# Input-phase ScalarE ordering and the cross-chunk carry scan of the SSM + MoE kernel

A Trainium2 kernel in raw Bass, reviewed for correctness before it was run.

## The reference

~~~python
import numpy as np
import jax
import jax.numpy as jnp
def _softmax(x, axis=-1):
    return jax.nn.softmax(x, axis=axis)
def _gelu(x):
    return jax.nn.gelu(x, approximate=True)
def _silu(x):
    return jax.nn.silu(x)
def _sigmoid(x):
    return jax.nn.sigmoid(x)
def _layernorm(x, axis=-1, eps=1e-05):
    m = jnp.mean(x, axis=axis, keepdims=True)
    v = jnp.var(x, axis=axis, keepdims=True)
    return (x - m) / jnp.sqrt(v + eps)
def _scatter_add(tgt, idx, src, axis=0):
    return tgt.at[idx].add(src)
def _segment_sum(src, seg, n):
    return jax.ops.segment_sum(src, seg, n)
kernel_name = 'mk_seq_preln_d1_jaxref_r4_2e23f5'
def setup_inputs(seed: int=0):
    np.random.seed(seed)
    _w = jnp.asarray
    def _L0_attn_setup():
        import jax, jax.numpy as jnp
        import numpy as np
        B, T, D_MODEL, D_STATE = (8, 512, 256, 64)
        key = jax.random.key(seed)
        ks = jax.random.split(key, 10)
        def lecun(k, shape):
            fan_in = shape[0]
            return jax.random.normal(k, shape, dtype=jnp.float32) / jnp.sqrt(jnp.float32(fan_in))
        return {'x': jax.random.normal(ks[0], (B, T, D_MODEL), dtype=jnp.float32), 'W_in': lecun(ks[1], (D_MODEL, D_STATE)), 'b_in': jnp.zeros((D_STATE,), dtype=jnp.float32), 'W_gate': lecun(ks[2], (D_MODEL, D_MODEL)), 'b_gate': jnp.zeros((D_MODEL,), dtype=jnp.float32), 'W_out': lecun(ks[3], (D_MODEL, D_MODEL)), 'b_out': jnp.zeros((D_MODEL,), dtype=jnp.float32), 'A': lecun(ks[4], (D_STATE, D_STATE)) * 0.1, 'Bm': lecun(ks[5], (D_STATE, D_STATE)), 'C': lecun(ks[6], (D_MODEL, D_STATE)), 'D': lecun(ks[7], (D_MODEL, D_STATE))}
    _L0_attn_in = _L0_attn_setup()
    def _L0_ffn_setup():
        import jax, jax.numpy as jnp
        import numpy as np
        B, T, D, E = (4, 256, 256, 8)
        HD = 4 * D
        key = jax.random.key(seed)
        k1, k2, k3, k4 = jax.random.split(key, 4)
        std = 0.5 * D ** (-0.5)
        bound = 3.0 ** 0.5 * std
        x = jax.random.normal(k1, (B, T, D), dtype=jnp.float32)
        router_w = jax.random.normal(k2, (E, D), dtype=jnp.float32) * 0.02
        expert_fc = jax.random.uniform(k3, (E, D, HD), dtype=jnp.float32, minval=-bound, maxval=bound)
        expert_proj = jax.random.normal(k4, (E, D, HD), dtype=jnp.float32) * 0.02
        return {'x': x, 'router_w': router_w, 'expert_fc': expert_fc, 'expert_proj': expert_proj}
    _L0_ffn_in = _L0_ffn_setup()
    _d = {'L0_attn_x': _L0_attn_in['x'], 'L0_attn_W_in': _L0_attn_in['W_in'], 'L0_attn_b_in': _L0_attn_in['b_in'], 'L0_attn_W_gate': _L0_attn_in['W_gate'], 'L0_attn_b_gate': _L0_attn_in['b_gate'], 'L0_attn_W_out': _L0_attn_in['W_out'], 'L0_attn_b_out': _L0_attn_in['b_out'], 'L0_attn_A': _L0_attn_in['A'], 'L0_attn_Bm': _L0_attn_in['Bm'], 'L0_attn_C': _L0_attn_in['C'], 'L0_attn_D': _L0_attn_in['D'], 'L0_ffn_router_w': _L0_ffn_in['router_w'], 'L0_ffn_expert_fc': _L0_ffn_in['expert_fc'], 'L0_ffn_expert_proj': _L0_ffn_in['expert_proj']}
    _x0 = _d['L0_attn_x']
    _d['L0_attn_x'] = jax.random.normal(jax.random.fold_in(jax.random.key(seed), 1), (2, 2048, 256), dtype=_x0.dtype)
    del _x0
    return _d
def reference(L0_attn_x, L0_attn_W_in, L0_attn_b_in, L0_attn_W_gate, L0_attn_b_gate, L0_attn_W_out, L0_attn_b_out, L0_attn_A, L0_attn_Bm, L0_attn_C, L0_attn_D, L0_ffn_router_w, L0_ffn_expert_fc, L0_ffn_expert_proj):
    def _L0_attn_ref(x, W_in, b_in, W_gate, b_gate, W_out, b_out, A, Bm, C, D):
        import jax, jax.numpy as jnp
        import numpy as np
        B, T, D_MODEL, D_STATE = (8, 512, 256, 64)
        u = x @ W_in + b_in
        gate = jax.nn.sigmoid(x @ W_gate + b_gate)
        u_t_first = jnp.swapaxes(u, 0, 1)
        h0 = jnp.zeros((x.shape[0], A.shape[0]), dtype=x.dtype)
        def step(h, u_t):
            h = h @ A + u_t @ Bm
            return (h, h)
        _, hs = jax.lax.scan(step, h0, u_t_first)
        hs = jnp.swapaxes(hs, 0, 1)
        y = jnp.einsum('btn,dn->btd', hs, C) + jnp.einsum('btn,dn->btd', u, D)
        y = y * gate
        return y @ W_out + b_out
    def _L0_ffn_ref(x, router_w, expert_fc, expert_proj):
        import jax, jax.numpy as jnp
        import numpy as np
        B, T, D, E = (4, 256, 256, 8)
        HD = 4 * D
        logits = jnp.einsum('btd,ed->bte', x, router_w)
        probs = jax.nn.softmax(logits, axis=-1)
        expert_ids = jnp.argmax(probs, axis=-1)
        mask = jax.nn.one_hot(expert_ids, E, dtype=x.dtype)
        h = jnp.einsum('btd,edh->ebth', x, expert_fc)
        h = jnp.square(jax.nn.relu(h))
        out_e = jnp.einsum('ebth,edh->ebtd', h, expert_proj)
        output = jnp.einsum('ebtd,bte->btd', out_e, mask)
        return output
    x = L0_attn_x
    x = x + _L0_attn_ref(_layernorm(x, axis=-1), L0_attn_W_in, L0_attn_b_in, L0_attn_W_gate, L0_attn_b_gate, L0_attn_W_out, L0_attn_b_out, L0_attn_A, L0_attn_Bm, L0_attn_C, L0_attn_D)
    x = x + _L0_ffn_ref(_layernorm(x, axis=-1), L0_ffn_router_w, L0_ffn_expert_fc, L0_ffn_expert_proj)
    return x
_drawn_inputs = setup_inputs
def setup_inputs(seed=0):
    import zlib
    import numpy as np
    out = dict(_drawn_inputs(seed))
    spreads = {'L0_attn_b_in': (0.0, 0.1), 'L0_attn_b_gate': (0.0, 0.324), 'L0_attn_b_out': (0.0, 0.1)}
    factors = {}
    for name, (base, spread) in spreads.items():
        noise = np.random.default_rng([zlib.crc32(name.encode()), seed]).standard_normal(out[name].shape)
        drawn = base * np.exp(spread * noise) if base else spread * noise
        out[name] = jnp.asarray(drawn.astype(out[name].dtype))
    for name, factor in factors.items():
        out[name] = (out[name] * factor).astype(out[name].dtype)
    return out
~~~

## The kernel before

This version passed the check below.

Parts that the change does not touch are left out, as marked.

~~~python
from contextlib import ExitStack
import concourse.bass as bass
from concourse import mybir
ALU = mybir.AluOpType
ACT = mybir.ActivationFunctionType
F32 = mybir.dt.float32
F32R = mybir.dt.float32r
I32 = mybir.dt.int32
U32 = mybir.dt.uint32
AX_X = mybir.AxisListType.X
P = 128
def ssm_moe_kernel(nc, x, w_in, b_in, w_gate, b_gate, w_out, b_out, a_mat, ab_t, b_mat, c_t, d_t,
                   router_t, fc, proj, out):
    NB, T, D = x.shape
    S = a_mat.shape[0]
    NE = router_t.shape[1]
    HD = fc.shape[3]
    KC = D // P
    HC = HD // P
    NJ = P
    L = T // NJ
    NR = NB * L
    NTOK = NB * T
    BC = NB * NJ
    ROW = D + 2
    TT = 2 * P
    NT = NTOK // TT + NE - 1
    NSLOT = 2 * (NT + 2)
    WC = KC * HD + HC * D
    EPS = 1e-5
    assert NB == 2 and KC == 2 and S == 64 and L == 16 and HC == 8 and NE == 8 and BC == TT
    x_rows = x.rearrange("b (j i) d -> j b i d", i=L)
    scratch = nc.dram_tensor("x1_rows", (NTOK + 1, ROW), F32, kind="Internal").ap()
    scratch_rows = scratch[0:NTOK, :].rearrange("(b j i) w -> j b i w", b=NB, i=L)
    with ExitStack() as ctx:
        def sem(name):
            return ctx.enter_context(nc.semaphore(name))
        def allocator(stack):
            def sb(name, shape, dt=F32):
                return stack.enter_context(nc.sbuf_tensor(name, shape, dt))
# ... lines 41 to 46 left out
        wl0 = sb("wl0", [P, WC], F32R)
        ident = sb("ident", [P, P])
        ones = sb("ones", [P, P])
        tri = sb("tri", [P, P])
# ... lines 51 to 85 left out
        sb = allocator(mixer)
        hu = sb("hu", [P, L, BC])
        xn = sb("xn", [P, 2, NB, D])
        xt_h = sb("xt_h", [P, 2, KC, BC], F32R)
        xt_l = sb("xt_l", [P, 2, KC, BC], F32R)
        x2t = sb("x2t", [P, 2, KC, BC])
        u_rows = sb("u_rows", [S, 2, BC])
        yg = sb("yg", [P, 2, KC, BC])
        w_in_s = sb("w_in_s", [P, KC, 2 * S])
        w_in_h = sb("w_in_h", [P, KC, 2 * S], F32R)
# ... lines 96 to 110 left out
        pow_t = sb("pow_t", [S, 4, S])
        carry_w = sb("carry_w", [S, 10, S])
        carry_t = sb("carry_t", [S, 5, S])
        chunk_w = sb("chunk_w", [S, L, S])
# ... lines 115 to 121 left out
        rstd = sb("rstd", [P, L, NB])
        sums_t = sb("sums_t", [P, NB, S])
        carry = sb("carry", [S, 2, NB, NJ])
        stats2 = sb("stats2", [P, 2, NB, 6])
        mv2 = sb("mv2", [P, 2, NB, 2])
# ... lines 127 to 136 left out
        bank = [ctx.enter_context(nc.psum_tensor(f"bank{n}", [P, 512], F32)) for n in range(6)]
        bank67 = ctx.enter_context(nc.psum_tensor("bank67", [P, 2, 512], F32))
# ... lines 139 to 160 left out
        s_ecp = sem("s_ecp")
        s_cmm = sem("s_cmm")
        s_ccp = sem("s_ccp")
        s_bias = sem("s_bias")
        s_h = sem("s_h")
# ... lines 166 to 207 left out
        QI = L // 4
        R_COUNT = 15
        NWL = 16 * 13
        HALF = WC // 2
# ... lines 212 to 216 left out
        def _(sp):
# ... lines 218 to 226 left out
            sp.dma_start(w_gate_s[:], w_gate.rearrange("(k p) s -> p k s", p=P)).then_inc(s_wl, 16)
            with nc.allow_non_contiguous_dma(reason="bias vectors"):
                for n in range(2):
                    sp.dma_start(b_in_s[n * S:(n + 1) * S, :],
# ... lines 231 to 241 left out
            for q in range(4):
                sp.wait_ge(s_nm, (q + 1) * QI)
                sp.wait_ge(s_rc, (q + 1) * QI)
                sp.dma_start(scratch_rows[:, :, q * QI:(q + 1) * QI, :],
                             rows[:, :, q * QI:(q + 1) * QI, :]).then_inc(s_st, 16)
            with sp.Fori(0, NE - 1) as e:
                sp.wait_ge(s_wsp, e + 1)
                sp.wait_ge(s_wsd, e + 1)
# ... lines 250 to 254 left out
        def _(pool):
# ... lines 256 to 258 left out
            pool.dma_start(scratch[NTOK:NTOK + 1, :], zero_row[:]).then_inc(s_out, 32)
            pool.affine_select(out=ident[:], in_=ones[:], compare_op=ALU.is_equal, fill=0.0, base=0,
                               pattern=[[-1, P]], channel_multiplier=1).then_inc(s_const, 1)
            pool.wait_ge(s_const, 3)
            pool.tensor_copy(powers[:, L, :], ident[0:S, 0:S]).then_inc(s_const, 1)
            pool.memset(eps_s[:], EPS).then_inc(s_const, 1)
            pool.affine_select(out=tri[:], in_=ones[:], compare_op=ALU.is_gt, fill=0.0, base=0,
                               pattern=[[1, P]], channel_multiplier=-1).then_inc(s_const, 1)
            pool.iota(prefer[:], pattern=[[-1, NE]], base=NE, channel_multiplier=0,
                      allow_small_or_imprecise_dtypes=True).then_inc(s_const, 1)
            pool.iota(lane[:], pattern=[[1, P]], base=0, channel_multiplier=0,
                      allow_small_or_imprecise_dtypes=True).then_inc(s_const, 1)
            pool.iota(token[:], pattern=[[1, L], [T, NB]], base=-NTOK, channel_multiplier=L,
                      allow_small_or_imprecise_dtypes=True).then_inc(s_const, 1)
            pool.wait_ge(s_wl, NWL)
            pool.tensor_scalar(w_in_h[:], w_in_s[:], 1.0, 0.0, ALU.mult, ALU.add).then_inc(s_split, 1)
            pool.tensor_scalar(w_gate_h[:], w_gate_s[:], 1.0, 0.0, ALU.mult, ALU.add).then_inc(s_split, 1)
            pool.wait_ge(s_split, 2)
            pool.tensor_tensor(w_in_l[:], w_in_s[:], w_in_h[:].bitcast(F32), ALU.subtract).then_inc(s_split, 1)
            pool.tensor_tensor(w_gate_l[:], w_gate_s[:], w_gate_h[:].bitcast(F32), ALU.subtract).then_inc(s_split, 1)
            def split_weights(par, nth):
                wait_apart(pool, (s_raw, (nth + 1) * 32))
                for n in range(2):
                    c = slice(n * HALF, (n + 1) * HALF)
                    pool.tensor_scalar(wh[par][:, c], wraw[:, c], 1.0, 0.0, ALU.mult, ALU.add).then_inc(s_wsh, 1)
                pool.wait_ge(s_wsh, (nth + 1) * 2)
                c = slice(HALF, WC)
                pool.tensor_tensor(wl[par][:, c], wraw[:, c], wh[par][:, c].bitcast(F32),
                                   ALU.subtract).then_inc(s_wsp, 1)
            with pool.Fori(0, L) as i:
                pool.wait_ge(s_xn, i + 1)
                for b in range(NB):
                    row = rows[:, b, bass.ds(i, 1), 0:D].rearrange("p o d -> p (o d)")
                    last = pool.tensor_tensor(row, row, b_out_s[:], ALU.add)
                last.then_inc(s_bias, 1)
            split_weights(0, 0)
# ... lines 295 to 304 left out
            def store(t):
                pool.tensor_copy(id_out[:], ids[:, bass.ds(t * 2, 2)]).then_inc(s_odc, 1)
                wait_apart(pool, (s_odc, t + 1), (s_res, t + 2))
                for h in range(2):
                    pool.indirect_dma_start(out[:, :], bass.IndirectOffsetOnAxis(ap=id_out[:, h:h + 1], axis=0),
                                            result[:, h, :], None, bounds_check=NTOK - 1, oob_is_err=False) \
                        .then_inc(s_out, 16)
            fetch(0)
# ... lines 313 to 318 left out
            def run_tiles(first, end):
                with pool.Fori(first, end) as t:
                    pool.wait_ge(s_xe, t + 2)
                    fetch(t + 2)
                    pool.wait_ge(s_out, t * 32 + 32)
                    store(t)
            with pool.Fori(0, NE // 2 - 1) as q:
                for par in range(2):
                    e = q * 2 + par
                    first, end = expert_tiles(e)
                    pool.wait_ge(s_pj, first + 1)
                    split_weights(1 - par, e + 1)
                    run_tiles(first, end)
            first, end = expert_tiles(NE - 2)
            pool.wait_ge(s_pj, first + 1)
            split_weights(1, NE - 1)
            run_tiles(first, end)
            first, end = expert_tiles(NE - 1)
            run_tiles(first, end)
            pool.wait_ge(s_out, end * 32 + 32)
        @block.scalar
        def _(act):
            def copies(n, pairs):
                act.wait_ge(s_pmm, n)
                for dst, src in pairs:
                    last = act.copy(dst, src)
                last.then_inc(s_pcp, 1)
            for n, m in enumerate((1, 2, 4, 8)):
                new = bank[5][0:S, 0:m * S]
                pairs = [(powers[:, L - 2 * m:L - m, :].rearrange("p k s -> p (k s)"), new),
                         (pow_t[:, n, :], bank[2][0:S, 0:S])]
                if m == 8:
                    pairs.append((carry_w[:, 0, :], bank[5][0:S, 0:S]))
                copies(n + 1, pairs)
            copies(5, [(chunk_w[:, 0:8, :].rearrange("p k s -> p (k s)"), bank[0][0:S, :]),
                       (chunk_w[:, 8:16, :].rearrange("p k s -> p (k s)"), bank[1][0:S, :])])
            for r in range(3):
                copies(6 + 2 * r, [(carry_w[:, 3 * r + 1, :], bank[5][0:S, 0:S]),
                                   (carry_t[:, 2 * r, :], bank[2][0:S, 0:S])])
                pairs = [(carry_w[:, 3 * r + 2:3 * r + 4, :].rearrange("p k s -> p (k s)"), bank[5][0:S, 0:2 * S])]
                if r < 2:
                    pairs.append((carry_t[:, 2 * r + 1, :], bank[2][0:S, 0:S]))
                copies(7 + 2 * r, pairs)
            act.wait_ge(s_const, 5)
            act.wait_ge(s_stat, 6)
            act.activation(std[:], var[:], ACT.Sqrt, bias=eps_s[:, 0:1]).then_inc(s_std, 1)
            act.wait_ge(s_wl, NWL)
            def block_a(i, par, free):
                act.wait_ge(s_xt, i + 1)
                if free:
                    act.wait_ge(s_g, i - 1)
                act.copy(xt_h[:, par, :, :].rearrange("p k c -> p (k c)"), bank[par][:, :]).then_inc(s_xth, 1)
                act.wait_ge(s_u, i + 1)
                if free:
                    act.wait_ge(s_e, i - 1)
                act.activation(u_rows[:, par, :], bank[2][0:S, 0:BC], ACT.Identity, bias=b_in_s[0:S, 0:1])
                act.activation(hu[S:2 * S, bass.ds(i, 1), :].rearrange("p o c -> p (o c)"), bank[2][S:2 * S, 0:BC],
                               ACT.Identity, bias=b_in_s[S:2 * S, 0:1]).then_inc(s_us, 1)
                act.wait_ge(s_g, i + 1)
                for m in range(KC):
                    last = act.activation(gate[:, m, bass.ds(i, 1), :].rearrange("p o c -> p (o c)"),
                                          bank[3 + par][:, m * BC:(m + 1) * BC], ACT.Sigmoid,
                                          bias=b_gate_s[:, m:m + 1])
                last.then_inc(s_gs, 1)
            block_a(0, 0, False)
            block_a(1, 1, False)
            with act.Fori(1, L // 2) as q:
                for par in range(2):
                    block_a(q * 2 + par, par, True)
            def block_b(i, par, upto=4 * L):
                if upto == 4 * L or upto < L - 1:
                    act.wait_ge(s_h, i + 1)
                    act.copy(hu[0:S, bass.ds(i + 1, 1), 0:NJ].rearrange("p o c -> p (o c)"),
                             bank[2][0:S, 0:NJ]).then_inc(s_hs0, 1)
                if upto == 4 * L or 1 <= upto < L + 1:
                    act.wait_ge(s_mv, i)
                    if upto >= 3:
                        act.wait_ge(s_rc, i - 2)
                    act.activation(std2[:, 1 - par, :], mv2[:, 1 - par, :, 1], ACT.Sqrt,
                                   bias=eps_s[:, 0:1]).then_inc(s_std2, 1)
                if upto == 4 * L or 3 <= upto < L + 3:
                    act.wait_ge(s_xt2, i - 2)
                    if upto >= 5:
                        act.wait_ge(s_lg, i - 4)
                    act.copy(x2t[:, 1 - par, :, :].rearrange("p k c -> p (k c)"),
                             bank[1 - par][:, :]).then_inc(s_x2s, 1)
            for i in range(6):
                block_b(i, i % 2, i)
            with act.Fori(3, L // 2 - 1) as q:
                for par in range(2):
                    block_b(q * 2 + par, par)
            for i in range(L - 2, L + 3):
                block_b(i, i % 2, i)
            act.wait_ge(s_rt, 2)
            act.activation(prob[:], prob[:], ACT.Exp).then_inc(s_exp, 1)
            def high_x(t):
                act.wait_ge(s_xet, t + 1)
                act.copy(xe_h[:].rearrange("p k c -> p (k c)"), bank[4][:, :]).then_inc(s_xeh, 1)
            act.wait_ge(s_ids, 1)
            high_x(0)
            with act.Fori(0, NE) as e:
                first = act.value_load(bounds[0:1, bass.ds(e, 1)], min_val=0, max_val=NT - 1)
                end = act.value_load(bounds[0:1, bass.ds(e + 1, 1)], min_val=1, max_val=NT)
                with act.Fori(first, end) as t:
                    def square(c):
                        act.wait_ge(s_relu, t * HC + (c + 1))
                        act.activation(hid_h[:, c, :], relu_s[:, c % 4, :], ACT.Square).then_inc(s_sqh, 1)
                    for c in range(HC):
                        act.wait_ge(s_fc, t * HC + (c + 1))
                        if c >= 4:
                            act.wait_ge(s_sqs, t * HC + (c - 3))
                        else:
                            act.wait_ge(s_xel, t + 1)
                        act.activation(relu_s[:, c % 4, :], bank[c % 4][:, 0:TT], ACT.Relu).then_inc(s_relu, 1)
# ... lines 433 to 437 left out
        def _(pe):
            def three_pass(dst, lhs, rhs, start, stop):
                pe.matmul(dst, lhs[1], rhs[0], start=start, stop=False)
                pe.matmul(dst, lhs[0], rhs[1], start=False, stop=False)
                return pe.matmul(dst, lhs[0], rhs[0], start=False, stop=stop)
            def one(dst, lhs, rhs):
                return pe.matmul(dst, lhs, rhs, start=True, stop=True)
            pe.wait_ge(s_ab, 32)
            at, bt = ab_t_s[:, 0:S], ab_t_s[:, S:2 * S]
# ... lines 447 to 457 left out
            for r in range(3):
                b1, b2 = carry_w[:, 3 * r, :], carry_w[:, 3 * r + 1, :]
                t2 = carry_t[:, 2 * r, :]
                if r:
# ... lines 462 to 464 left out
                pe.wait_ge(s_pcp, 6 + 2 * r)
                last = one(bank[5][0:S, 0:2 * S], t2, carry_w[:, 3 * r:3 * r + 2, :].rearrange("p k s -> p (k s)"))
                if r < 2:
                    last = one(bank[2][0:S, 0:S], b2, t2)
# ... lines 469 to 471 left out
            one(bank[3][:, 0:D], ab_t_s[:], c_t_s[:]).then_inc(s_yc, 1)
            def turn(src, par, done):
                for k in range(KC):
                    for b in range(NB):
                        last = pe.transpose(bank[par][:, k * BC + b * NJ:k * BC + (b + 1) * NJ],
                                            src[:, par, b, k * P:(k + 1) * P], ident[:])
                last.then_inc(done, 1)
            def turn_a(i, par, free):
                pe.wait_ge(s_xn, i + 1)
                if free:
                    pe.wait_ge(s_xtl, i - 1)
                turn(xn, par, s_xt)
            def block_a(i, par, nth):
                pe.wait_ge(s_xtl, i + 1)
                xs = lambda k: (xt_h[:, par, k, :], xt_l[:, par, k, :])
                if nth:
                    pe.wait_ge(s_us, i)
                for k in range(KC):
                    last = three_pass(bank[2][:, 0:BC], (w_in_h[:, k, :], w_in_l[:, k, :]), xs(k), k == 0, k == KC - 1)
                last.then_inc(s_u, 1)
                if nth >= 2:
                    pe.wait_ge(s_gs, i - 1)
                for m in range(KC):
                    for k in range(KC):
                        w = (w_gate_h[:, k, m * P:(m + 1) * P], w_gate_l[:, k, m * P:(m + 1) * P])
                        last = three_pass(bank[3 + par][:, m * BC:(m + 1) * BC], w, xs(k), k == 0, k == KC - 1)
                last.then_inc(s_g, 1)
                pe.wait_ge(s_us, i + 1)
                for b in range(NB):
                    last = pe.matmul(bank67[:, b, 0:S], u_rows[:, par, b * NJ:(b + 1) * NJ],
                                     chunk_w[:, bass.ds(i, 1), :].rearrange("p o s -> p (o s)"),
                                     start=(nth == 0), stop=(nth == L - 1))
                last.then_inc(s_e, 1)
            pe.wait_ge(s_split, 4)
            pe.wait_ge(s_pcp, 11)
            turn_a(0, 0, False)
            turn_a(1, 1, False)
            pe.wait_ge(s_ycs, 2)
            block_a(0, 0, 0)
            turn_a(2, 0, True)
            block_a(1, 1, 1)
            with pe.Fori(1, L // 2 - 1) as q:
                for par in range(2):
                    i = q * 2 + par
                    turn_a(i + 1, 1 - par, True)
                    block_a(i, par, 2)
            turn_a(L - 1, 1, True)
            block_a(L - 2, 0, L - 2)
            block_a(L - 1, 1, L - 1)
            pe.wait_ge(s_ecp, 1)
            for b in range(NB):
                last = pe.transpose(bank[0][0:S, b * NJ:(b + 1) * NJ], sums_t[:, b, :], ident[:])
            last.then_inc(s_cmm, 1)
            for r in range(4):
                pe.wait_ge(s_ccp, r + 1)
                dst = bank[1 - r % 2][0:S, 0:BC]
                pe.matmul(dst, ident[0:S, 0:S], carry[:, r % 2, :, :].rearrange("p b j -> p (b j)"),
                          start=True, stop=False)
                dst = dst.rearrange("p (b j) -> p b j", b=NB)
                terms = range(1, 4 if r < 3 else 2)
                for k in terms:
                    far = k * 4 ** r
                    last = pe.matmul(dst[:, :, far:], carry_w[:, 3 * r + k - 1, :],
                                     carry[:, r % 2, :, 0:NJ - far], start=False, stop=(k == terms[-1]))
                last.then_inc(s_cmm, 1)
            def block_b(i, par, upto=4 * L):
                live = lambda lo, hi: upto == 4 * L or lo <= upto < hi
                if live(0, L - 1):
                    if upto == 0:
                        pe.wait_ge(s_ccp, 5)
                    else:
                        pe.wait_ge(s_hs0, i)
                        pe.wait_ge(s_hs1, i)
                    for b, dst in enumerate((bank[2][0:S, 0:NJ], bank67[0:S, 1, 0:NJ])):
                        last = one(dst, step_w[:], hu[:, bass.ds(i, 1), b * NJ:(b + 1) * NJ]
                                   .rearrange("p o c -> p (o c)"))
                    last.then_inc(s_h, 1)
                if live(0, L):
                    if upto == L - 1:
                        pe.wait_ge(s_hs0, i)
                        pe.wait_ge(s_hs1, i)
                    if upto >= 2:
                        pe.wait_ge(s_yg, i - 1)
                    for m in range(KC):
                        last = one(bank[3 + par][:, m * BC:(m + 1) * BC], ycat[:, m * P:(m + 1) * P],
                                   hu[:, bass.ds(i, 1), :].rearrange("p o c -> p (o c)"))
                    last.then_inc(s_y, 1)
                if live(1, L + 1):
                    pe.wait_ge(s_yg, i)
                    if upto >= 2:
                        pe.wait_ge(s_x1, i - 1)
                    for b in range(NB):
                        for m in range(KC):
                            last = pe.matmul(bank[5][:, b * D:(b + 1) * D], yg[:, 1 - par, m, b * NJ:(b + 1) * NJ],
                                             w_out_s[:, m, :], start=(m == 0), stop=(m == KC - 1))
                    last.then_inc(s_o, 1)
                if live(3, L + 3):
                    pe.wait_ge(s_xn2, i - 2)
                    if upto >= 5:
                        pe.wait_ge(s_x2s, i - 4)
                    turn(xn, 1 - par, s_xt2)
                if live(4, L + 4):
                    pe.wait_ge(s_x2s, i - 3)
                    for b in range(NB):
                        for k in range(KC):
                            last = pe.matmul(bank67[:, 0, bass.ds(i * (NB * NE) + (b * NE - 4 * NB * NE), NE)],
                                             x2t[:, par, k, b * NJ:(b + 1) * NJ], router_s[:, k, :],
                                             start=(k == 0), stop=(k == KC - 1))
                    last.then_inc(s_lg, 1)
            pe.wait_ge(s_ycs, 2)
            for i in range(6):
                block_b(i, i % 2, i)
            with pe.Fori(3, L // 2 - 1) as q:
                for par in range(2):
                    block_b(q * 2 + par, par)
# ... lines 587 to 598 left out
            def turn_x(t):
                pe.wait_ge(s_xe, t + 1)
                for k in range(KC):
                    for h in range(2):
                        last = pe.transpose(bank[4][:, k * TT + h * P:k * TT + (h + 1) * P],
                                            xe[:, h, k * P:(k + 1) * P], ident[:])
                last.then_inc(s_xet, 1)
            pe.wait_ge(s_ids, 1)
            pe.sem_inc(s_pj, 1)
            turn_x(0)
            with pe.Fori(0, NE // 2) as q:
                for par in range(2):
                    e = q * 2 + par
                    first = pe.value_load(bounds[0:1, bass.ds(e, 1)], min_val=0, max_val=NT - 1)
                    end = pe.value_load(bounds[0:1, bass.ds(e + 1, 1)], min_val=1, max_val=NT)
                    wait_apart(pe, (s_wsp, e + 1), (s_wsd, e + 1))
                    with pe.Fori(first, end) as t:
                        def hidden(c):
                            if c >= 4:
# ... lines 618 to 643 left out
        def _(dve):
            for q in range(4):
                dve.wait_ge(s_x[q], 16 * NB)
                with dve.Fori(q * QI, (q + 1) * QI) as i:
                    for b in range(NB):
                        last = dve.bn_stats(stats[:, bass.ds(i, 1), b, :].rearrange("p o s -> p (o s)"),
                                            rows[:, b, bass.ds(i, 1), 0:D].rearrange("p o d -> p (o d)"))
                    last.then_inc(s_bn0, 1)
            dve.wait_ge(s_bn0, L)
            dve.tensor_tensor(mean_sum[:], stats[:, :, :, 1], stats[:, :, :, 4], ALU.add).then_inc(s_stat, 1)
            dve.tensor_tensor(mean_dif[:], stats[:, :, :, 1], stats[:, :, :, 4], ALU.subtract).then_inc(s_stat, 1)
            dve.tensor_tensor(var_sum[:], stats[:, :, :, 2], stats[:, :, :, 5], ALU.add).then_inc(s_stat, 1)
            dve.wait_ge(s_stat, 3)
            dve.tensor_scalar(neg_mean[:], mean_sum[:], -0.5, None, ALU.mult).then_inc(s_stat, 1)
# ... lines 658 to 660 left out
            dve.scalar_tensor_tensor(out=var[:], in0=var_sum[:], scalar=1.0 / D, in1=mean_dif[:],
                                     op0=ALU.mult, op1=ALU.add).then_inc(s_stat, 1)
            dve.wait_ge(s_std, 1)
            dve.reciprocal(rstd[:], std[:]).then_inc(s_stat, 1)
            dve.wait_ge(s_yc, 1)
            dve.tensor_copy(ycat[0:S, :], bank[3][0:S, 0:D]).then_inc(s_ycs, 1)
            dve.tensor_tensor(ycat[S:2 * S, :], bank[3][S:2 * S, 0:D], d_t_s[S:2 * S, :], ALU.add).then_inc(s_ycs, 1)
            dve.wait_ge(s_stat, 7)
            def norm1(i, par, free):
                if free:
                    dve.wait_ge(s_xt, i - 1)
                for b in range(NB):
                    last = dve.tensor_scalar(xn[:, par, b, :],
                                             rows[:, b, bass.ds(i, 1), 0:D].rearrange("p o d -> p (o d)"),
                                             neg_mean[:, bass.ds(i, 1), b], rstd[:, bass.ds(i, 1), b],
                                             ALU.add, ALU.mult)
                last.then_inc(s_xn, 1)
            def low1(i, par):
                dve.wait_ge(s_xth, i + 1)
                dve.tensor_tensor(xt_l[:, par, :, :].rearrange("p k c -> p (k c)"), bank[par][:, :],
                                  xt_h[:, par, :, :].rearrange("p k c -> p (k c)").bitcast(F32),
                                  ALU.subtract).then_inc(s_xtl, 1)
            norm1(0, 0, False)
            norm1(1, 1, False)
            low1(0, 0)
            norm1(2, 0, True)
            low1(1, 1)
            with dve.Fori(1, L // 2 - 1) as q:
                for par in range(2):
                    i = q * 2 + par
                    norm1(i + 1, 1 - par, True)
                    low1(i, par)
            norm1(L - 1, 1, True)
            low1(L - 2, 0)
            low1(L - 1, 1)
            dve.memset(hu[0:S, 0, 0:1], 0.0)
            dve.memset(hu[0:S, 0, NJ:NJ + 1], 0.0)
            dve.wait_ge(s_e, L)
            dve.tensor_copy(sums_t[:], bank67[:, :, 0:S]).then_inc(s_ecp, 1)
            dve.wait_ge(s_cmm, 1)
            dve.tensor_copy(carry[:, 0, :, :].rearrange("p b j -> p (b j)"), bank[0][0:S, 0:BC]).then_inc(s_ccp, 1)
            for r in range(4):
                dve.wait_ge(s_cmm, r + 2)
                src = bank[1 - r % 2][0:S, 0:BC]
                if r < 3:
                    dve.tensor_copy(carry[:, 1 - r % 2, :, :].rearrange("p b j -> p (b j)"), src).then_inc(s_ccp, 1)
            dve.tensor_copy(hu[0:S, 0, :].rearrange("p (b j) -> p b j", b=NB)[:, :, 1:NJ],
                            src.rearrange("p (b j) -> p b j", b=NB)[:, :, 0:NJ - 1]).then_inc(s_ccp, 1)
            def low_weights(par, nth):
                dve.wait_ge(s_wsh, nth * 2 + 1)
                dve.tensor_tensor(wl[par][:, 0:HALF], wraw[:, 0:HALF], wh[par][:, 0:HALF].bitcast(F32),
                                  ALU.subtract).then_inc(s_wsd, 1)
            def block_b(i, par, upto=4 * L):
                live = lambda lo, hi: upto == 4 * L or lo <= upto < hi
                if live(0, L - 1):
                    dve.wait_ge(s_h, i + 1)
                    dve.tensor_copy(hu[0:S, bass.ds(i + 1, 1), NJ:BC].rearrange("p o c -> p (o c)"),
                                    bank67[0:S, 1, 0:NJ]).then_inc(s_hs1, 1)
                if live(0, L):
                    dve.wait_ge(s_y, i + 1)
                    if upto >= 2:
                        dve.wait_ge(s_o, i - 1)
                    dve.tensor_tensor(yg[:, par, :, :], bank[3 + par][:, :].rearrange("p (m c) -> p m c", m=KC),
                                      gate[:, :, bass.ds(i, 1), :].rearrange("p m o c -> p m (o c)"),
                                      ALU.mult).then_inc(s_yg, 1)
                if live(2, L + 2):
                    dve.wait_ge(s_std2, i - 1)
                    dve.reciprocal(rows[:, :, bass.ds(i - 2, 1), D + 1].rearrange("p b o -> p (b o)"),
                                   std2[:, par, :]).then_inc(s_rc, 1)
                    dve.wait_ge(s_rc, i - 1)
                    if upto >= 4:
                        dve.wait_ge(s_xt2, i - 3)
                    for b in range(NB):
                        row = rows[:, b, bass.ds(i - 2, 1), :].rearrange("p o w -> p (o w)")
                        last = dve.tensor_scalar(xn[:, par, b, :], row[:, 0:D], row[:, D:D + 1],
                                                 row[:, D + 1:D + 2], ALU.add, ALU.mult)
                    last.then_inc(s_xn2, 1)
                if live(1, L + 1):
                    dve.wait_ge(s_o, i)
                    dve.wait_ge(s_bias, i)
                    x1 = rows[:, :, bass.ds(i - 1, 1), 0:D].rearrange("p b o d -> p b (o d)")
                    dve.tensor_tensor(x1, bank[5][:, :].rearrange("p (b d) -> p b d", b=NB), x1,
                                      ALU.add).then_inc(s_x1, 1)
                    wait_apart(dve, (s_x1, i))
                    for b in range(NB):
# ... lines 746 to 755 left out
            for i in range(6):
                block_b(i, i % 2, i)
                if i == 0:
                    low_weights(0, 0)
            with dve.Fori(3, L // 2 - 1) as q:
                for par in range(2):
                    block_b(q * 2 + par, par)
# ... lines 763 to 778 left out
            dve.wait_ge(s_exp, 1)
            link(dve.tensor_reduce(rsum[:], prob[:], AX_X, ALU.add))
            link(dve.reciprocal(rmax[:], rsum[:]))
            link(dve.tensor_tensor(pick[:], prob[:], over_e(rmax[:]), ALU.mult))
# ... lines 783 to 786 left out
            link(dve.tensor_tensor(onehot[:], pick[:], over_e(rmax[:]), ALU.is_equal))
            src = onehot
            for n, far in enumerate((1, 2, 4, 8, 16)):
                dst = count[1 - n % 2]
                dve.tensor_copy(dst[:, 0:far, :], src[:, 0:far, :])
                link(dve.tensor_tensor(dst[:, far:, :], src[:, far:, :], src[:, 0:NR - far, :], ALU.add))
                src = dst
            assert chain[0] == R_COUNT
            dve.wait_ge(s_cnt, 1)
            link(dve.tensor_scalar(tiles_i[:], bank[1][:, 0:NE], float(TT - 1), None, ALU.add))
            link(dve.tensor_single_scalar(pos_i[:, 0:NE], tiles_i[:], TT.bit_length() - 1, ALU.logical_shift_right))
            link(dve.tensor_scalar(tiles[:], pos_i[:, 0:NE], 1.0, None, ALU.max))
            es = tiles
            for n, far in enumerate((1, 2, 4)):
                dst = ends[n % 2]
                dve.tensor_copy(dst[:, 0:far], es[:, 0:far])
                link(dve.tensor_tensor(dst[:, far:], es[:, far:], es[:, 0:NE - far], ALU.add))
                es = dst
            dve.memset(bounds[:, 0:1], 0)
            dve.tensor_copy(bounds[:, 1:NE + 1], es[:])
            link(dve.tensor_tensor(ends[1][:], es[:], tiles[:], ALU.subtract))
            link(dve.scalar_tensor_tensor(out=base[:], in0=ends[1][:], scalar=float(TT), in1=bank[0][:, 0:NE],
                                          op0=ALU.mult, op1=ALU.add))
            link(dve.tensor_tensor(pick[:], src[:], over_r(base[:]), ALU.add))
            link(dve.tensor_tensor(prob[:], pick[:], onehot[:], ALU.mult))
            link(dve.tensor_reduce(rsum[:], prob[:], AX_X, ALU.add))
            link(dve.tensor_scalar(pos_i[:], rsum[:], -1.0, None, ALU.add))
            dve.tensor_single_scalar(lo_i[:], pos_i[:], P - 1, ALU.bitwise_and)
            link(dve.tensor_single_scalar(hi_i[:], pos_i[:], P.bit_length() - 1, ALU.logical_shift_right))
# ... lines 816 to 826 left out
            dve.wait_ge(s_slot, 1)
            dve.tensor_scalar(ids[:], bank[2][:, 0:NSLOT], float(NTOK), None, ALU.add).then_inc(s_ids, 1)
            def prepare(t):
                dve.wait_ge(s_in, t * 32 + 32)
                dve.tensor_copy(kept[:, bass.ds(t % 2, 1), :, :].rearrange("p o h d -> p (o h) d"),
                                fetched[:, :, 0:D])
                for h in range(2):
                    last = dve.tensor_scalar(xe[:, h, :], fetched[:, h, 0:D], fetched[:, h, D:D + 1],
                                             fetched[:, h, D + 1:D + 2], ALU.add, ALU.mult)
                last.then_inc(s_xe, 1)
            def low_x(t):
# ... lines 838 to 843 left out
            def run_tiles(first, end):
                with dve.Fori(first, end) as t:
                    def low_square(c):
                        dve.wait_ge(s_sqs, t * HC + (c + 1))
# ... lines 848 to 850 left out
                    for c in range(HC):
                        dve.wait_ge(s_relu, t * HC + (c + 1))
                        dve.wait_ge(*((s_sql, t * HC + (c - 3)) if c >= 4 else (s_xel, t + 1)))
                        dve.tensor_tensor(sq_s[:, c % 4, :], relu_s[:, c % 4, :], relu_s[:, c % 4, :],
                                          ALU.mult).then_inc(s_sqs, 1)
# ... lines 856 to 864 left out
                    dve.tensor_tensor(result, bank67[:, :, 0:D],
                                      kept[:, bass.ds(t % 2, 1), :, :].rearrange("p o h d -> p (o h) d"),
                                      ALU.add).then_inc(s_res, 1)
            dve.wait_ge(s_ids, 1)
            dve.sem_inc(s_res, 1)
            prepare(0)
            low_x(0)
            with dve.Fori(0, NE // 2 - 1) as q:
                for par in range(2):
                    e = q * 2 + par
# ... lines 875 to 882 left out
def kernel(**inputs):
    import numpy as _np
    import concourse.bacc as _bacc
    from concourse import mybir as _mybir
    from concourse.bass_utils import run_bass_kernel_spmd as _run
    g = {k: _np.asarray(v) for k, v in inputs.items()}
    fc = g["L0_ffn_expert_fc"]
    pj = g["L0_ffn_expert_proj"]
    ne, d, hd = fc.shape
    lay = {
        "x_in": g["L0_attn_x"],
# ... lines 894 to 907 left out
    }
    nc = _bacc.Bacc("TRN2", target_bir_lowering=False, num_devices=1)
    arrays, args = {}, []
    for name, a in lay.items():
        a = _np.ascontiguousarray(a)
        arrays[f"{name}_dram"] = a
        args.append(nc.dram_tensor(f"{name}_dram", a.shape, _mybir.dt.from_np(a.dtype), kind="ExternalInput").ap())
    nb, t, d = lay["x_in"].shape
    args.append(nc.dram_tensor("out_dram", (nb * t, d), _mybir.dt.float32, kind="ExternalOutput").ap())
    ssm_moe_kernel(nc, *args)
# ... lines 918 to 920 left out
~~~

## The change

In the input phase, ScalarE now copies the next step's transposed activations right after the current step's u rows, ahead of the gate sigmoids, so VectorE and TensorE get their next operand sooner. The carry scan over the 128 chunks is split per batch: each batch keeps its own PSUM bank, and the two chains alternate between TensorE and VectorE. The identity matmul that brought the old carry into PSUM is gone. VectorE copies the unchanged prefix and adds the old carry while it evacuates the rest.

~~~diff
--- before.py
+++ after.py
@@ -362,30 +362,36 @@
             act.wait_ge(s_const, 5)
             act.wait_ge(s_stat, 6)
             act.activation(std[:], var[:], ACT.Sqrt, bias=eps_s[:, 0:1]).then_inc(s_std, 1)
             act.wait_ge(s_wl, NWL)
-            def block_a(i, par, free):
+            def high1(i, par, free):
                 act.wait_ge(s_xt, i + 1)
                 if free:
                     act.wait_ge(s_g, i - 1)
                 act.copy(xt_h[:, par, :, :].rearrange("p k c -> p (k c)"), bank[par][:, :]).then_inc(s_xth, 1)
+            def block_a(i, par, free, more=True):
                 act.wait_ge(s_u, i + 1)
                 if free:
                     act.wait_ge(s_e, i - 1)
                 act.activation(u_rows[:, par, :], bank[2][0:S, 0:BC], ACT.Identity, bias=b_in_s[0:S, 0:1])
                 act.activation(hu[S:2 * S, bass.ds(i, 1), :].rearrange("p o c -> p (o c)"), bank[2][S:2 * S, 0:BC],
                                ACT.Identity, bias=b_in_s[S:2 * S, 0:1]).then_inc(s_us, 1)
+                if more:
+                    high1(i + 1, 1 - par, free or par == 1)
                 act.wait_ge(s_g, i + 1)
                 for m in range(KC):
                     last = act.activation(gate[:, m, bass.ds(i, 1), :].rearrange("p o c -> p (o c)"),
                                           bank[3 + par][:, m * BC:(m + 1) * BC], ACT.Sigmoid,
                                           bias=b_gate_s[:, m:m + 1])
                 last.then_inc(s_gs, 1)
+            high1(0, 0, False)
             block_a(0, 0, False)
             block_a(1, 1, False)
-            with act.Fori(1, L // 2) as q:
+            with act.Fori(1, L // 2 - 1) as q:
                 for par in range(2):
                     block_a(q * 2 + par, par, True)
+            block_a(L - 2, 0, True)
+            block_a(L - 1, 1, True, more=False)
             def block_b(i, par, upto=4 * L):
                 if upto == 4 * L or upto < L - 1:
                     act.wait_ge(s_h, i + 1)
                     act.copy(hu[0:S, bass.ds(i + 1, 1), 0:NJ].rearrange("p o c -> p (o c)"),
@@ -519,27 +525,23 @@
             block_a(L - 2, 0, L - 2)
             block_a(L - 1, 1, L - 1)
             pe.wait_ge(s_ecp, 1)
             for b in range(NB):
-                last = pe.transpose(bank[0][0:S, b * NJ:(b + 1) * NJ], sums_t[:, b, :], ident[:])
-            last.then_inc(s_cmm, 1)
+                pe.transpose(bank[b][0:S, 0:NJ], sums_t[:, b, :], ident[:]).then_inc(s_cmm, 1)
             for r in range(4):
-                pe.wait_ge(s_ccp, r + 1)
-                dst = bank[1 - r % 2][0:S, 0:BC]
-                pe.matmul(dst, ident[0:S, 0:S], carry[:, r % 2, :, :].rearrange("p b j -> p (b j)"),
-                          start=True, stop=False)
-                dst = dst.rearrange("p (b j) -> p b j", b=NB)
                 terms = range(1, 4 if r < 3 else 2)
-                for k in terms:
-                    far = k * 4 ** r
-                    last = pe.matmul(dst[:, :, far:], carry_w[:, 3 * r + k - 1, :],
-                                     carry[:, r % 2, :, 0:NJ - far], start=False, stop=(k == terms[-1]))
-                last.then_inc(s_cmm, 1)
+                for b in range(NB):
+                    pe.wait_ge(s_ccp, r * NB + b + 1)
+                    for k in terms:
+                        far = k * 4 ** r
+                        last = pe.matmul(bank[b][0:S, far:NJ], carry_w[:, 3 * r + k - 1, :],
+                                         carry[:, r % 2, b, 0:NJ - far], start=(k == 1), stop=(k == terms[-1]))
+                    last.then_inc(s_cmm, 1)
             def block_b(i, par, upto=4 * L):
                 live = lambda lo, hi: upto == 4 * L or lo <= upto < hi
                 if live(0, L - 1):
                     if upto == 0:
-                        pe.wait_ge(s_ccp, 5)
+                        pe.wait_ge(s_ccp, 5 * NB)
                     else:
                         pe.wait_ge(s_hs0, i)
                         pe.wait_ge(s_hs1, i)
                     for b, dst in enumerate((bank[2][0:S, 0:NJ], bank67[0:S, 1, 0:NJ])):
@@ -696,17 +698,27 @@
             dve.memset(hu[0:S, 0, 0:1], 0.0)
             dve.memset(hu[0:S, 0, NJ:NJ + 1], 0.0)
             dve.wait_ge(s_e, L)
             dve.tensor_copy(sums_t[:], bank67[:, :, 0:S]).then_inc(s_ecp, 1)
-            dve.wait_ge(s_cmm, 1)
-            dve.tensor_copy(carry[:, 0, :, :].rearrange("p b j -> p (b j)"), bank[0][0:S, 0:BC]).then_inc(s_ccp, 1)
+            for b in range(NB):
+                dve.wait_ge(s_cmm, b + 1)
+                dve.tensor_copy(carry[:, 0, b, :], bank[b][0:S, 0:NJ]).then_inc(s_ccp, 1)
             for r in range(4):
-                dve.wait_ge(s_cmm, r + 2)
-                src = bank[1 - r % 2][0:S, 0:BC]
-                if r < 3:
-                    dve.tensor_copy(carry[:, 1 - r % 2, :, :].rearrange("p b j -> p (b j)"), src).then_inc(s_ccp, 1)
-            dve.tensor_copy(hu[0:S, 0, :].rearrange("p (b j) -> p b j", b=NB)[:, :, 1:NJ],
-                            src.rearrange("p (b j) -> p b j", b=NB)[:, :, 0:NJ - 1]).then_inc(s_ccp, 1)
+                for b in range(NB):
+                    near = carry[:, r % 2, b, :]
+                    far = 4 ** r
+                    dve.wait_ge(s_ccp, r * NB + b + 1)
+                    if r < 3:
+                        dst = carry[:, 1 - r % 2, b, :]
+                        dve.tensor_copy(dst[:, 0:far], near[:, 0:far])
+                    else:
+                        dst = hu[0:S, 0, b * NJ + 1:(b + 1) * NJ]
+                        near = near[:, 0:NJ - 1]
+                        dve.tensor_copy(dst[:, 0:far], near[:, 0:far])
+                    dve.wait_ge(s_cmm, (r + 1) * NB + b + 1)
+                    width = near.shape[1]
+                    dve.tensor_tensor(dst[:, far:width], bank[b][0:S, far:width], near[:, far:width],
+                                      ALU.add).then_inc(s_ccp, 1)
             def low_weights(par, nth):
                 dve.wait_ge(s_wsh, nth * 2 + 1)
                 dve.tensor_tensor(wl[par][:, 0:HALF], wraw[:, 0:HALF], wh[par][:, 0:HALF].bitcast(F32),
                                   ALU.subtract).then_inc(s_wsd, 1)
~~~

## The check

The check is the build for the chip, then a run in the instruction-level simulator with its race detector on. The run must end, and the outputs must be finite and agree with the reference within bounds. The ways it can end:

A. it passes
B. a data race: two accesses to the same memory (SBUF, PSUM or DRAM) that nothing orders, a PSUM bank conflict among them
C. a semaphore race: a wait that different increments can meet, or an increment or clear that is not ordered with a wait and can change what the wait sees
D. deadlock or hang: instructions wait on each other for ever, whether the build finds the cycle, the simulator stops, or the run times out
E. NaN or inf turns up in an output or on the way
F. wrong values: finite, but they differ from the reference by more than the check allows
G. a read of memory that was never written or still holds another tile's data, or an access out of bounds
H. the build refuses the kernel: no space, an operand or instruction that the hardware rules do not allow, or a check of the builder such as low-precision accumulation
I. the chip stops the program with an error

## The review, before the run

**ScalarE order, coverage.** `high1` must run once for each step 0..15. Step 0 is explicit, and `block_a(i)` issues i+1. The calls are 0 and 1, the loop q=1..6 (i=2..13), then 14, then 15 with `more=False`. So `high1` covers 0..15 and `block_a` covers 0..15.

**Deadlock in the input phase.** `high1(i+1)` waits `s_xt >= i+2` before gate i. TensorE issues `turn_a(i+1)` before `block_a(i)` everywhere: turns 0 and 1 before block 0, turn 2 before block 1, the loop likewise, turn 15 before block 14. ScalarE has already passed `s_u >= i+1`, so that turn and gate matmul i-1 are both issued. No new cycle appears.

**xt_h and xt_l reuse.**
- `high1(2)` gets `free or par == 1`, which is True, and waits `s_g >= 1`. Block 0's matmuls have finished reading slot 0.
- In general `s_g >= i` protects slot 1-par from block i-1.
- VectorE's read of the old `xt_h` in `low1(i-1)` is covered because `turn_a(i+1)` waited `s_xtl >= i`.
- `low1(i+1)` inherits the same protection through `s_xth`.

**Orders that the old sequence implied.** Formerly `s_xth` also meant that the previous gate was done.
- TensorE does not need that, because it waits `s_gs >= i-1` itself before reusing `bank[3 + par]`.
- `block_b(0)` writes bank 3 and relies on gate 14. Gate 14 still precedes the `s_us` increment to 16 on ScalarE, and `block_a(15)` waits for that.
- `block_b(1)` writes bank 4 after `s_hs0 >= 1`, which follows gate 15 on ScalarE.
- Bank 2 is still guarded by `s_us >= i`.

**Carry scan counts.**
- `s_cmm`: transposes give 1 and 2; round r, batch b gives 2(r+1)+b+1. VectorE waits `(r + 1) * NB + b + 1`, which is 3, 4, …, 9, 10.
- `s_ccp`: first copies give 1 and 2; round r gives 2(r+1)+b+1, ending at 10. TensorE waits `r * NB + b + 1`, which is 1..8. `block_b` waits `5 * NB` = 10.
- Each semaphore has one incrementing engine, so no wait can be met by the wrong increment.
- The alternating waits advance: cmm 1, 2 → ccp 1, 2 → cmm 3, 4 → ccp 3, 4, and so on.

**Banks 0 and 1.** The second transpose now goes straight to bank 1. `block_a(15)` waited `s_xtl >= 16`, so `low1(15)` and the ScalarE copy before it have finished. During the scan, TensorE rewrites `bank[b]` only after the `s_ccp` increment of VectorE's last read of it. While VectorE reads bank 0, TensorE can only be in bank 1, and vice versa.

**Accumulation.** The k=1 matmul has `start=True` and writes `far:NJ` with far=4^r. The k=2 and k=3 ranges are suffixes of it, so they add onto set bits. The PSUM page of the Trainium skill says a first matmul clears only the bits of its own bank and quadrants. With one bank per batch, neither chain clears the other. Stale columns 0:4^r are never read, because VectorE reads `far:width` with the same far. A final matmul that covers only a suffix existed before the change.

**carry reuse.** The prefix copy of round r overwrites the slot TensorE read in round r-1. VectorE waited for that round's `s_cmm` before its previous add. Its own earlier read of the slot is closed by the self-wait on `s_ccp`. The un-signalled copy is followed by a signalled op on the same engine, as in the `count` scan.

**Last round, the least trusted place.** Here `near` is 127 wide and far=64. `hu` columns 1..64 take carry 0..63, and columns 65..127 take bank columns 64..126 plus the old carry. Batch 1 starts at column 129. Columns 0 and 128 are the memsets. The shapes agree: [64, 64] and [64, 63].

**Operands and numerics.** The add has one PSUM and one SBUF input, both fp32 starting at partition 0. An fp32 add replaces the identity pass, so accuracy is not worse. No new SBUF is allocated. The remaining risk is an old count of these semaphores in code not shown.

Chances: A 91%, B 3%, C 1%, D 2%, E 0.5%, F 1.5%, G 0.5%, H 0.4%, I 0.1%.

Forecast: A

## The result

The version passed the check.

## An earlier try

An earlier version of this change failed with a data race:

~~~text
RaceCondition: Single-core race (core 0)
READ(carry) without proper synchronization with prior op WRITE(carry) which is DVE instruction #93, but this READ is only synchronized with DVE instructions through #92.
Prior Instruction I-2115 : DVE TensorCopy wait:S[s_cmm]>=1 out=[dt.float32@carry_set:[[512, 64], [1, 128]]] in=[dt.float32@bank0_set:[[512, 64], [1, 128]]]  update:S[s_ccp]++1
Current Instruction I-2118 : DVE TensorCopy out=[dt.float32@carry_set+256:[[512, 64], [1, 1]]] in=[dt.float32@carry_set:[[512, 64], [1, 1]]] 
~~~

From that version to this one:

~~~diff
--- before.py
+++ after.py
@@ -700,18 +700,19 @@
             dve.wait_ge(s_e, L)
             dve.tensor_copy(sums_t[:], bank67[:, :, 0:S]).then_inc(s_ecp, 1)
             for b in range(NB):
                 dve.wait_ge(s_cmm, b + 1)
                 dve.tensor_copy(carry[:, 0, b, :], bank[b][0:S, 0:NJ]).then_inc(s_ccp, 1)
             for r in range(4):
                 for b in range(NB):
                     near = carry[:, r % 2, b, :]
                     far = 4 ** r
+                    dve.wait_ge(s_ccp, r * NB + b + 1)
                     if r < 3:
                         dst = carry[:, 1 - r % 2, b, :]
                         dve.tensor_copy(dst[:, 0:far], near[:, 0:far])
                     else:
                         dst = hu[0:S, 0, b * NJ + 1:(b + 1) * NJ]
                         near = near[:, 0:NJ - 1]
                         dve.tensor_copy(dst[:, 0:far], near[:, 0:far])
                     dve.wait_ge(s_cmm, (r + 1) * NB + b + 1)
                     width = near.shape[1]
~~~

## Which parts matter

Each of these was run through the same check:

- the change without its part at lines 523 to 536 (from `last = pe.transpose(bank[0][0:S, b * NJ:(b + 1) * NJ], sums_t[:, b, :]`) of the kernel before: read memory that it had not written, or went out of bounds ("RuntimeError: Attempt to read data for sbuf tensor carry (id: 80) accessed memory that's partially uninitialized")
- the change without its part at lines 541 to 708 (from `pe.wait_ge(s_ccp, 5)`) of the kernel before: failed with a data race ("RaceCondition: Single-core race (core 0) / WRITE(carry) without proper synchronization with prior op READ(carry) which is PE instruction #412, but this WRITE is only synchronized with PE instructions through #411. / Prior Instruction I-1134 :  PE Matmult wait:S[s_ccp]>=2 out=[dt.float32@bank1_set+1:[[512, 64], [1, 127]]] in=[dt.float32@carry_set+128:[[512, 64], [1, 127]], dt.float32@carry_w_set:[[640, 64], [1, 64]]] start_tensor_calc=True stop_tensor_calc=False tile_size=(64, 64) tile_position=(0, 0) ")

## Why

**The VectorE self-wait.** Each scan step on VectorE starts by copying columns of `near`, which an earlier VectorE instruction wrote. The line that orders this is `dve.wait_ge(s_ccp, r * NB + b + 1)`. The earlier try had no such line and failed. The detector paired the first batch-0 copy into `carry` with the next prefix copy, which read one column of it, both on VectorE.

The Trainium skill's VectorE page says that program order on that engine does not make a read after a write safe without a semaphore.

The counts fit. The first copies bring `s_ccp` to 1 and 2, and the add of round r, batch b, brings it to 2(r+1)+b+1. The wait value 2r+b+1 is therefore the increment of the instruction that last wrote this batch's `near`. For r = 1 and 2 that same instruction, the add of round r-1, last read the slot that the prefix copy now overwrites; at r = 3 the copy writes `hu` instead. One wait closes both hazards. It cannot block for ever, because VectorE has already issued 2r+b+2 increments by then.

**TensorE's reads of `carry`.** Round r, for r = 1 and 2, overwrites the slot that TensorE read in round r-1. Before the round r-1 add for the same batch, VectorE waited `dve.wait_ge(s_cmm, (r + 1) * NB + b + 1)`, which follows that round's last matmul for the batch.

The run with the new TensorE scan, the old `pe.wait_ge(s_ccp, 5)` and the old VectorE code shows the ordering at work. It raced on a matmul that waits `S[s_ccp]>=2` and reads `carry_set+128`: round 0, batch 1, k=1. Two transposes now increment `s_cmm`, so the old wait `r + 2` = 3 at r=1 is met by batch 0's last matmul. This agrees with the report, which orders the write only through #411, one instruction before #412. The writing instruction is not printed, so its round is a reading of the code.

**First fill of `carry`.** TensorE now reads only `carry[:, r % 2, b, ...]` after the count for that batch. The old TensorE code with the new VectorE code read uninitialised `carry`. It waited for one increment and then took both batches, while VectorE filled batch 1 only at `s_cmm` 2. Both sides had to change together.

**Banks.** Batch b stays in `bank[b]`. In the four rounds TensorE rewrites it only after the `s_ccp` increment of the VectorE copy or add that last read it. Bank 1 is free for its transpose because `block_a(L - 1, 1, L - 1)` waits `s_xtl` = 16, after both readers of step 15.

**Numbers.** The k=1 matmul starts the group over `far:NJ`, and later terms cover suffixes of that range. The add reads from the same `far`, so stale columns are never used. Moving `start` to k=2 in this issue order would overwrite the k=1 products in the columns the two terms share (not run). `5 * NB` equals the final count of 10. A wait left at 5 would already be met when TensorE reaches it, since its own scan waits go up to 8, so it could read `hu[:, 0, :]` before the round 3 adds complete it (not run by itself).

**ScalarE order.** `high1` covers steps 0 to 15 once each. `more=False` matters: `high1(16)` would wait for `s_xt` 17, and the `turn_a` calls give 16 increments, so ScalarE would hang (not run). The `s_g` wait in `high1` looks redundant, since TensorE issues `turn_a(i + 1)` after `block_a(i - 1)`. Dropping it might not fail.

**Not settled.** No run isolates the ScalarE part, so its safety rests on the full pass and on reading. No run shows whether the change is faster.

## On a chip

No run on a chip is shown. The prefix copies carry no increment of their own, and their readers rely on the add that follows on the same engine. The skill's VectorE page reports that one intervening VectorE op removed the stale reads it measured, which bears on VectorE's own later reads, not on TensorE's, and does not test this kernel.

## The review in hindsight

The forecast was right. The deciding step was the count of `s_ccp` and `s_cmm` over four rounds and two batches, with one incrementing engine each.

The review has one real gap. It says "Its own earlier read of the slot is closed by the self-wait on `s_ccp`." That is the write-after-read side only, and it arises only in rounds 1 and 2. The hazard that broke the earlier try was the read after write on `near`, already present at r=0, and the review never names it. The same line `dve.wait_ge(s_ccp, r * NB + b + 1)` closes it, so the conclusion holds. Had that line been absent, the bullet as written would not have pointed at the first failure.

The review also accepted the `s_g` wait as the guard of `xt_h` without noticing that TensorE's issue order already implies it. That does no harm.

## What to carry to other kernels

When a producer and a consumer move onto the same engine, look for a semaphore wait between them even though the program order is plain. The missing VectorE self-wait was a race here. When a scan is split into interleaved chains, recount every wait on both engines: a semaphore that gains increments lets an old wait pass early, as both runs with one side left out show. For each self-wait, list the read-after-write and the write-after-read that it must cover.
